# A change to a kernel

A Trainium2 kernel in raw Bass. Each change is traced through the code before it is run; then its result is given, and at the end why.

## The inputs

From the reference program:

~~~python
kernel_name = 'mk_gps_d2_gnn_r32_a1d1ba'
~~~

The reference program's inputs, by name, type and shape:

~~~text
x: float32 [3125, 256]
src: int32 [50000]
dst: int32 [50000]
edge_attr_3: float32 [50000, 3]
L0_gnn_W: float32 [256, 256]
L0_gnn_a_src: float32 [8, 32]
L0_gnn_a_dst: float32 [8, 32]
L0_gnn_edge_W: float32 [256, 3]
L0_gnn_edge_b: float32 [256]
L0_gnn_bias: float32 [256]
L0_mix_wq: float32 [256, 256]
L0_mix_wk: float32 [256, 256]
L0_mix_wv: float32 [256, 256]
L0_mix_wo: float32 [256, 256]
L0_mix_bo: float32 [256]
L0_mix_ln_k_g: float32 [64]
L0_mix_ln_k_b: float32 [64]
L0_mix_ln_v_g: float32 [64]
L0_mix_ln_v_b: float32 [64]
L0_ffn_gate_w: float32 [256, 8]
L0_ffn_gate_b: float32 [8]
L0_ffn_w1: float32 [8, 256, 1024]
L0_ffn_b1: float32 [8, 1024]
L0_ffn_w2: float32 [8, 1024, 256]
L0_ffn_b2: float32 [8, 256]
L1_gnn_W1: float32 [256, 512]
L1_gnn_att_src1: float32 [4, 128]
L1_gnn_att_dst1: float32 [4, 128]
L1_gnn_b1: float32 [512]
L1_gnn_W2: float32 [512, 256]
L1_gnn_att_src2: float32 [1, 256]
L1_gnn_att_dst2: float32 [1, 256]
L1_gnn_b2: float32 [256]
L1_mix_W_qkv: float32 [256, 384]
L1_mix_W_out: float32 [128, 256]
L1_mix_b_out: float32 [256]
L1_ffn_router_w: float32 [32, 256]
L1_ffn_router_b: float32 [32]
L1_ffn_W1: float32 [32, 256, 64]
L1_ffn_b1: float32 [32, 64]
L1_ffn_W2: float32 [32, 64, 256]
L1_ffn_b2: float32 [32, 256]
~~~

## The kernel

This version passes the check below. Parts that the changes do not touch are left out, as marked.

~~~python
from contextlib import ExitStack
import concourse.bass as bass
from concourse import mybir
F32 = mybir.dt.float32
BF16 = mybir.dt.bfloat16
I32 = mybir.dt.int32
FP8 = mybir.dt.float8e4
ALU = mybir.AluOpType
ACT = mybir.ActivationFunctionType
AX = mybir.AxisListType.X
P = 128
N = 3125
D = 256
E = 50000
# ... lines 15 to 18 left out
EB = 256
NB = -(-E // EB)
W = NB + NT - 1
SUB = EB // P
WS = W * SUB
# ... lines 24 to 28 left out
H0, DH0 = 8, 32
MH, MD = 4, 64
# ... lines 31 to 37 left out
WSP = 448
C0, C1, C2 = 16, 32, 112
ROW0 = H0 * (DH0 + 1)
# ... lines 41 to 43 left out
EARLY = {H1: 56, 1: 52}
STAGED_BLOCKS = [b for b in range(NB) if b % 10 in (2, 5, 8)]
RING = 37
AT_SLOT, AT_COUNT = 32, 64
KQ = 5
EARLY0 = 26
HELD_AT = 5120
PEN_AT = {H0: 9900, H1: 10300, 1: 3100}
class Program:
    def __init__(self, nc, stack):
        self.nc, self.stack, self.used = nc, stack, []
    def sbuf(self, name, shape, dt=F32):
        return self.stack.enter_context(self.nc.sbuf_tensor(name, shape, dt))
    def dram(self, name, shape, dt=F32):
        return self.nc.dram_tensor(name, shape, dt, kind="Internal").ap()
class Stage:
    def __init__(self, prog, name):
        self.prog, self.nc, self.name = prog, prog.nc, name
# ... lines 62 to 64 left out
    def sem(self, name):
        s = self.nc.alloc_semaphore(f"{self.name}_{name}")
        self.sems.append(s)
        return s
    def sem_sw(self, name):
        return self.nc.alloc_semaphore(f"{self.name}_{name}")
    def sbuf(self, name, shape, dt=F32):
        return self.stack.enter_context(self.nc.sbuf_tensor(f"{self.name}_{name}", shape, dt))
    def psum(self, name, shape, dt=F32):
# ... lines 74 to 89 left out
        self.prog.used = self.sems
# ... lines 91 to 99 left out
    return engine.bass.Fori(first, last, engines=[engine.engine], head_slot={engine.engine: 0})
class Steps:
    def __init__(self, engine, sem):
        self.engine, self.sem, self.n = engine, sem, 0
# ... lines 104 to 115 left out
    part = slice(c * U, (c + 1) * U)
# ... lines 117 to 128 left out
    part = slice(c * U, (c + 1) * U)
# ... lines 130 to 133 left out
    part = slice(c * U, (c + 1) * U)
# ... lines 135 to 139 left out
def items_project_l0(prog, K, A):
    with Stage(prog, "items") as st:
# ... lines 142 to 154 left out
        count = st.sbuf("count", [P, NT - 1])
# ... lines 156 to 198 left out
        s_xn, s_across, s_xt, s_h, s_hout, s_adout, s_one, s_table = (
# ... lines 200 to 206 left out
        s_count = st.sem("count")
        s_total = st.sem("total")
        s_gather = st.sem_sw("gather")
        s_rows = st.sem("rows")
# ... lines 211 to 221 left out
        block = st.block()
# ... lines 223 to 293 left out
        def _(pool):
# ... lines 295 to 308 left out
            for c in range(WC):
                at = [bass.IndirectOffsetOnAxis(ap=b_col[:, c, a:a + 1], axis=0) for a in range(3)]
# ... lines 311 to 318 left out
            def step(ins):
                n[0] += 1
                ins.then_inc(s_dve, 1)
                dve.wait_ge(s_dve, n[0])
# ... lines 323 to 424 left out
def order_edges(prog, K, A):
    SLOTS = NB * EB
    L = SLOTS // P
    dst = A["dst"].rearrange("b e -> (b e)")
    with Stage(prog, "order") as st:
        here = K.xn[:, 0:2, :].rearrange("p t d -> p (t d)")[:, 0:L].bitcast(I32)
        after = K.xn[:, 2:4, :].rearrange("p t d -> p (t d)")[:, 0:L].bitcast(I32)
# ... lines 432 to 441 left out
        hot = st.sbuf("hot", [P, P])
        count = st.sbuf("count", [P, P])
# ... lines 444 to 447 left out
        pairs = K.arena_a[:, 0:2 * L].bitcast(I32).rearrange("p (j a) -> p j a", a=2)
# ... lines 449 to 455 left out
        s_hot, s_mm, s_used, s_rank, s_step, s_split = (st.sem(n) for n in ("hot", "mm", "used", "rank", "step", "split"))
        block = st.block()
# ... lines 458 to 468 left out
        def _(pool):
# ... lines 470 to 476 left out
            with pool.If(unsorted > 0):
                pool.wait_ge(s_copy, 48)
                for turn, (pi, ai, po, ao) in enumerate(((A["pair"], A["attr_rows"], K.pair_a, K.attr_a),
# ... lines 480 to 484 left out
                    with pool.Fori(0, L) as b:
                        pool.wait_ge(s_used, 2 * L * turn + L + b + 1)
                        pool.nop(nofuse=True)
                        pool.dma_start(pair[:, :], pi[bass.ds(b * P, P), :]).then_inc(s_read, 16)
                        pool.dma_start(attr[:, :], ai[bass.ds(b * P, P), :]).then_inc(s_load, 16)
# ... lines 490 to 492 left out
                        at = bass.IndirectOffsetOnAxis(ap=rank[:, 0:1], axis=0)
                        pool.indirect_dma_start(po, at, pair[:, :], None).then_inc(s_sent, 16)
                        pool.indirect_dma_start(ao, at, attr[:, :], None).then_inc(s_sent, 16)
                        pool.wait_ge(s_sent, 32 * (L * turn + b + 1))
                        pool.nop(nofuse=True).then_inc(s_step, 1)
                pool.dma_start(pairs, K.pair_b.rearrange("(p j) a -> p j a", p=P)).then_inc(s_load, 16)
# ... lines 499 to 508 left out
        def _(pe):
# ... lines 510 to 514 left out
            with pe.If(unsorted > 0):
                with pe.Fori(0, 4 * L) as b:
                    pe.wait_ge(s_hot, b + 1)
# ... lines 518 to 521 left out
        def _(dve):
            dve.wait_ge(s_in, 64)
            dve.tensor_tensor(falls, here, after, ALU.is_gt).then_inc(s_dve, 1)
# ... lines 525 to 530 left out
            with dve.If(unsorted > 0):
                def one_hot(turn, b, n):
# ... lines 533 to 540 left out
                    dve.tensor_scalar(hot[:, :], digit_id[:, :], digit[:, 0:1], None, ALU.is_equal).then_inc(s_hot, 1)
                    dve.wait_ge(s_mm, n + 1)
                dve.sem_inc(s_used, 1)
# ... lines 544 to 570 left out
                for a in range(2):
                    dve.tensor_copy(planes[:, a, :].bitcast(I32), pairs[:, :, a]).then_inc(s_split, 1)
# ... lines 573 to 576 left out
def early_terms(K):
    n = 2 * SUB * H0
    fits = (WSP - WS) // (2 * SUB) + (K.al.shape[1] - WSP * H0) // n
    far = NT * 2 * D
    return K.al[:, WS * H0:WS * H0 + fits * n], K.arena_a[:, far:far + (EARLY0 - fits) * n]
# ... lines 582 to 584 left out
def linear_attention_l0(prog, K, A):
    with Stage(prog, "mix0") as st:
        GS, QR = 2 * SUB, 3
        kv = K.arena_a[:, 0:NT * 2 * D].rearrange("p (t d) -> p t d", t=NT)
        flat = K.xn[:, :, :].rearrange("p t d -> p (t d)")
        square = flat[:, 0:U * 2 * D].rearrange("p (t d) -> p t d", t=U)
        rows = flat[:, U * 2 * D:U * 2 * D + QR * GS * (ROW0 + H0)].rearrange("p (q k r) -> p q k r", q=QR, k=GS)
        terms = [home.rearrange("p (g k h) -> p g k h", k=GS, h=H0) for home in early_terms(K)]
# ... lines 593 to 598 left out
        groups = U * 2 * MH
        gsum = st.sbuf("gsum", [P, groups])
        gmean = st.sbuf("gmean", [P, groups])
        gsq = st.sbuf("gsq", [P, groups])
        gstd = st.sbuf("gstd", [P, groups])
        grstd = st.sbuf("grstd", [P, groups])
# ... lines 605 to 608 left out
        by_head = [part[:, :, :, 0:DH0] for part in near_h]
        feats = K.tab0[:, :, :].rearrange("p t (h r) -> p t h r", h=H0)[:, :, :, 0:DH0]
        home = NT * 3 * (D + H0) // 2
        temps = [flat[:, n * U * D:(n + 1) * U * D] for n in range(2)] + [K.arena_a[:, home + n * U * D:home + (n + 1) * U * D] for n in range(2)]
# ... lines 613 to 616 left out
        part_is = st.sbuf("part_is", [R, 3])
        rest = st.sbuf("rest", [P, NT, H0])
        HB = NB // 2
        block_i = flat[0:HB, 0:2 * EB].rearrange("p (c e) -> p c e", c=2)
        block_f = flat[0:HB, 2 * EB:4 * EB].rearrange("p (c e) -> p c e", c=2)
# ... lines 622 to 628 stand in the diff
        ps_m = st.psum("ps_m", [P, 2, 512])
        s_gath, gathered = K.gath, list(K.gathered)
        s_kept = [st.sem(f"kept{q}") for q in range(QR)]
        s_w, s_kv, s_kvout, s_dve, s_cen, s_sq, s_var, s_std, s_norm = (
            st.sem(n) for n in ("w", "kv", "kvout", "dve", "cen", "sq", "var", "std", "norm"))
# ... lines 634 to 637 left out
        block = st.block()
        @block.sync
        def _(sp):
            sp.dma_start(block_i.bitcast(I32), K.src_s.rearrange("(c p) e -> p c e", c=2)).then_inc(s_block, 16)
# ... lines 642 to 647 left out
            sp.dma_start(wot[:, :, :], A["m0_wot"].rearrange("(k p) n -> p k n", p=P)).then_inc(s_w, 16)
            sp.dma_start(wq[:, :, :], A["m0_wq"].rearrange("(k p) n -> p k n", p=P)).then_inc(s_w, 16)
            sp.dma_start(enc_w[:, :], A["g0_enc"]).then_inc(s_encw, 16)
            load_rows(sp, s_bias, bias[:, 0, :], A["g0_b"])
            load_rows(sp, s_bias, bias[:, 1, :], A["m0_bo"])
# ... lines 653 to 659 stand in the diff
                sp.wait_ge(s_kept[q], 32 * len(range(q, EARLY0, QR)))
        @block.gpsimd
# ... lines 662 to 674 stand in the diff
            for c in range(2):
                for k in range(SUB):
                    ins = pe.transpose(ps_m[:, 0, (c * SUB + k) * HB:(c * SUB + k + 1) * HB], block_f[:, c, k * P:(k + 1) * P], K.ident[0:HB, 0:HB])
            ins.then_inc(s_cols, 1)
            pe.wait_ge(s_wkv, 16 * 2)
# ... lines 680 to 706 left out
        def _(act):
            def tile_out(t):
                act.wait_ge(s_kv, t + 1)
                act.activation(kv[:, t, :], ps_kv[:, t % 4, :], ACT.Copy).then_inc(s_kvout, 1)
# ... lines 711 to 719 left out
            def middle(u):
                act.wait_ge(s_rest, u + 1)
                act.activation(by_head[1][:, u * U:(u + 1) * U], temps[u % 4], ACT.Copy).then_inc(s_round, 1)
            def low(u):
                act.wait_ge(s_lower, u + 1)
                act.activation(by_head[2][:, u * U:(u + 1) * U], temps[u % 4], ACT.Copy).then_inc(s_low, 1)
            act.wait_ge(s_c, 1)
            for u in range(NT // U):
                t = slice(u * U, (u + 1) * U)
                act.activation(by_head[0][:, t], feats[:, t], ACT.Copy).then_inc(s_round, 1)
# ... lines 730 to 732 left out
            middle(4)
            for u in range(1, 5):
                low(u)
        @block.vector
        def _(dve):
# ... lines 738 to 743 stand in the diff
            step(dve.tensor_tensor(index[far], index[far], ahead[far], ALU.subtract))
            dve.tensor_scalar(K.window[AT_COUNT:AT_COUNT + 32, :], index[AT_COUNT:AT_COUNT + 32], 1.0, None, ALU.add)
            step(dve.tensor_scalar(laps[far], index[far], float(RING), None, ALU.is_ge))
# ... lines 747 to 755 stand in the diff
            for c in range(NT // U):
                part = kv[:, c * U:(c + 1) * U, :].rearrange("p t (g d) -> p (t g) d", d=MD)
                view = kv[:, c * U:(c + 1) * U, :].rearrange("p t (a h d) -> p t a h d", a=2, h=MH)
                dve.wait_ge(s_kvout, (c + 1) * U)
                step(dve.tensor_reduce(gsum[:, :], part, AX, ALU.add))
                step(dve.tensor_scalar(gmean[:, :], gsum[:, :], 1.0 / MD, None, ALU.mult))
                dve.tensor_tensor(part, part, gmean[:, :].unsqueeze(2).broadcast_to([P, groups, MD]), ALU.subtract).then_inc(s_cen, 1)
# ... lines 763 to 770 left out
                step(dve.tensor_tensor(part, part, grstd[:, :].unsqueeze(2).broadcast_to([P, groups, MD]), ALU.mult))
# ... lines 772 to 784 left out
            dve.tensor_copy(kvo[:, :, :], ps_m[:, :, 0:D]).then_inc(s_kvos, 1)
# ... lines 786 to 803 left out
            split3(step, [near_h[c][:, :, :, DH0] for c in range(3)], K.att_n[:, :, H0:2 * H0], [rest[:, :, :]] * 2)
# ... lines 805 to 815 left out
        for q in range(QR):
            K.gathered[q] += 16 * GS * len(range(q, EARLY0, QR))
def edge_scores_l0(prog, K, A):
    H, C = H0, C0
    with Stage(prog, "score0") as st:
        G, Q, U2, QR = 2, 5, 2, 6
        GS = G * SUB
        R = ENC_ROWS
# ... lines 824 to 832 stand in the diff
        rows = K.arena_b[:, 0:QR * GS * (ROW0 + H)].rearrange("p (q k r) -> p q k r", q=QR, k=GS)
        ps_en = st.psum("ps_en", [P, U2, 512])
# ... lines 835 to 850 stand in the diff
        block = st.block()
        @block.sync
        def _(sp):
            def load(g):
                q = g % Q
                if g >= Q:
                    sp.wait_ge(s_hot, g - Q + 1)
                    sp.wait_ge(s_en, G * (g - Q + 1))
                planes = K.edge_rows[g:g + 1, :].rearrange("g (m a e) -> g m a e", m=G, a=2)[:, :, 0, :]
                sp.dma_start(rel[:, q, :].rearrange("p (m e) -> p m e", m=G),
                             planes.partition_broadcast(P).rearrange("p g m e -> p (g m) e")).then_inc(s_load[q], 16)
                sp.dma_start(attr[:, q, :], bass.AP(tensor=K.attr_parts.tensor, offset=g * (G * EB), ap=[[0, 3], [W * EB, R // 3], [1, G * EB]])).then_inc(s_load[q], 16)
# ... lines 863 to 870 stand in the diff
            for g in range(groups):
                for n in range(due(g), due(g + 1)):
# ... lines 873 to 880 stand in the diff
            st.clear_stale(pool)
# ... lines 882 to 892 stand in the diff
            pe.wait_ge(s_one, 1)
            with aligned(pe, 0, turns) as i:
                for q in range(Q):
                    g = i * Q + q
                    pe.wait_ge(s_hot, g + 1)
                    for m in range(G):
                        w = g * G + m
                        window = pe.value_load(K.window[0:1, bass.ds(w, 1)], min_val=0, max_val=NT - 1)
                        edges = [slice(m * EB + s * P, m * EB + (s + 1) * P) for s in range(SUB)]
                        pe.wait_ge(s_prod, w + 1)
                        for s in range(SUB):
                            ins = pe.matmul(ps_en[:, m, s * D:(s + 1) * D], lhsT=attr[:, q, edges[s]], rhs=K.enc_rows[:, :], start=True, stop=True)
                        ins.then_inc(s_en, 1)
                        for s in range(SUB):
                            for c in range(3):
                                ins = pe.matmul(ps_hd[:, m, s, 0:D + H], lhsT=hot[:, q, edges[s]],
                                                rhs=near[:, window, c, :], start=(c == 0), stop=(c == 2))
                        ins.then_inc(s_hd, 1)
        @block.scalar
        def _(act):
            def encode(i, q):
                for m in range(G):
                    w = (i * Q + q) * G + m
# ... lines 916 to 931 stand in the diff
                g = i * Q + q
                dve.wait_ge(s_load[q], 32 * (i + 1))
                dve.wait_ge(s_hd, G * g + G)
                dve.tensor_scalar(hot[:, q, :], rel[:, q, :], K.iota_part[:, 0:1], None, ALU.is_equal).then_inc(s_hot, 1)
            def scores(i, q, m):
                w = (i * Q + q) * G + m
# ... lines 938 to 947 stand in the diff
                    if q + 2 < Q:
                        one_hot(i, q + 2)
                    elif not tail:
# ... lines 951 to 956 stand in the diff
            one_hot(0, 0)
            one_hot(0, 1)
# ... lines 959 to 971 stand in the diff
            view = K.al[:, 0:WSP * H].rearrange("p (c j h) -> p j c h", c=C, h=H)
            dve.memset(turned[:, J - spare_rows:, C - 1, :] if J >= spare_rows else turned[:, :, C - spare_rows // J:, :], -BIG)
            for j in range(J):
                n = -(-(WS - j) // J)
                ins = dve.scalar_tensor_tensor(turned[:, j, 0:n, :], view[:, j, 0:n, :], NEG_SLOPE, view[:, j, 0:n, :], ALU.mult, ALU.max)
            ins.then_inc(s_fin, 1)
            dve.wait_ge(s_fin, 2)
        for q in range(QR):
            K.gathered[q] += 16 * GS * len(range(q, late, QR))
def gather_rows(pool, K, column, table, rows, units, s_free):
    Q = rows.shape[1]
    for n, unit in enumerate(units):
# ... lines 984 to 986 left out
        for s in range(SUB):
            pool.indirect_dma_start(rows[:, q, s, :], None, table,
                                    bass.IndirectOffsetOnAxis(ap=column[:, unit * SUB + s:unit * SUB + s + 1], axis=0)).then_inc(K.gath[q], 16)
def store_rows(queue, K, kept, first, rows, count, s_free):
    Q = rows.shape[1]
    for n in range(count):
        q = n % Q
        queue.wait_ge(K.gath[q], K.gathered[q] + 16 * SUB * (n // Q + 1))
        queue.dma_start(kept[(first + n) * EB:(first + n + 1) * EB, :].rearrange("(s p) r -> p s r", p=P),
                        rows[:, q, :, :]).then_inc(s_free[q], 16)
    for q in range(Q):
        queue.wait_ge(s_free[q], 16 * len(range(q, count, Q)))
# ... lines 999 to 1001 left out
def edge_scores_l1(prog, K, name, H, C, RW, table, kept, A):
    with Stage(prog, name) as st:
        G, Q, QL = 2, 5, 10
        GS = G * SUB
        T3 = NT + 3
        TN = NT + 1
        al = K.al[:, 0:WS * H].rearrange("p (s h) -> p s h", h=H)
        flat = K.xn[:, :, :].rearrange("p t d -> p (t d)")
        hot_bits = st.sbuf("hot", [P, QL, G * EB], BF16)
        hot = hot_bits[:, :, :].bitcast(FP8).rearrange("p q (m a e) -> p q m a e", m=G, a=2)
        spare = K.arena_a[:, K.arena_a.shape[1] - WS * T3 // 2:] if H == 1 else K.arena_b[:, 0:WS * T3 // 2]
        pick = spare.bitcast(BF16).rearrange("p (k n) -> p k n", n=T3)
        at = WS * H1
        cols = 3 * TN if H == 1 else H * T3
        prod = flat[:, at:at + Q * GS * cols].rearrange("p (q k n) -> p q k n", q=Q, k=GS)
# ... lines 1017 to 1030 left out
        s_terms, s_turn, s_near, s_mm, s_prod, s_red, s_fin = (
            st.sem(n) for n in ("terms", "turn", "near", "mm", "prod", "red", "fin"))
# ... lines 1033 to 1035 left out
        L = WSP // C * P
# ... lines 1037 to 1042 left out
        block = st.block()
        @block.sync
        def _(sp):
# ... lines 1046 to 1048 left out
            with aligned(sp, 0, turns) as i:
                for q in range(QL):
                    g = i * QL + q
                    sp.wait_ge(s_mm, g + 1)
                    sp.dma_start(hot_bits[:, q, :], K.hots[bass.ds(g * P, P), :]).then_inc(s_load[q], 16)
# ... lines 1054 to 1066 left out
        def _(pe):
            pe.sem_inc(s_mm, QL)
# ... lines 1069 to 1076 left out
            for g in range(W // G):
                    q = g % QL
                    pe.wait_ge(s_load[q], 16 * (g // QL + 1))
                    pe.wait_ge(s_prod, g + 1)
# ... lines 1081 to 1172 left out
def segment_softmax(prog, K, name, H, C, keep_max=None, RW=0, table=None, kept=None, A=None):
    J = WSP // C
    R, L = C * H, J * P
    G = 4 if J % 4 == 0 else 2
    with Stage(prog, name) as st:
        al = K.al[:, 0:WSP * H].rearrange("p (s h) -> p s h", h=H)
# ... lines 1179 to 1197 left out
        early, late = (EARLY[H], len(staged) - EARLY[H]) if table is not None else (0, 0)
# ... lines 1199 to 1209 left out
        block = st.block()
# ... lines 1211 to 1295 left out
        def _(dve):
            n = [0]
            def step(ins):
                n[0] += 1
                ins.then_inc(s_step, 1)
                dve.wait_ge(s_step, n[0])
# ... lines 1302 to 1306 left out
            for d, (out, reset, data, last) in enumerate(((run[:, :], pen_p, score[:, :], L - 1),
# ... lines 1308 to 1315 left out
                flat = [ends_row[:, d, a, :, :].rearrange("p h c -> p (h c)")[:, order] for a in range(2)]
# ... lines 1317 to 1333 left out
def aggregate(prog, K, name, H, RW, table, kept, acc, extra):
    X = extra.shape[2]
    B = 1 if RW <= 512 else 2
    part = -(-(RW + X) // B)
    with Stage(prog, name) as st:
        U2, QH, J = 4, 5, J1
        QS, QD = 3, 7
        size = SUB * B * part
        HALF = 1 if B > 1 else SUB
        al = K.al[:, 0:WS * H].rearrange("p (s h) -> p s h", h=H)
# ... lines 1344 to 1348 left out
        hot = st.sbuf("hot", [P, QH, SUB, P])
        ps = st.psum("ps", [P, U2, B, 512])
        s_gath, gathered = K.gath, list(K.gathered)
        s_rows = [st.sem(f"rows{q}") for q in range(QS)]
        s_ready, s_act, s_sum, s_acc, s_pad, s_one, s_away = (st.sem(n) for n in ("ready", "act", "sum", "acc", "pad", "one", "away"))
        by_act = HALF == SUB
        AHEAD = 3
        if by_act:
            away = st.sbuf("away", [P, 2, SUB, P])
            one = st.sbuf("one", [P, 1])
        direct = [w for w in range(W) if w not in STAGED]
        rows, landed = {}, {}
# ... lines 1361 to 1367 left out
        block = st.block()
# ... lines 1369 to 1387 left out
        def _(act):
# ... lines 1389 to 1400 left out
            for w in range(W):
# ... lines 1402 to 1405 left out
                if HALF < SUB:
                    for h in range(H):
                        cols = rows[w][:, 1, h * (RW // H):(h + 1) * (RW // H)]
# ... lines 1409 to 1426 left out
        def _(dve):
            def message(i, j):
# ... lines 1429 to 1432 left out
                sem, at, per_turn = landed[j]
# ... lines 1434 to 1437 left out
            def add(i, j):
                w = i * J + j
                window = dve.value_load(K.window[0:1, bass.ds(w, 1)], min_val=0, max_val=NT - 1)
# ... lines 1441 to 1461 left out
def aggregate_blocks(prog, K, table, kept, acc, extra):
    RW, X = D + 1, extra.shape[2]
    QM, QH, U2, QS, LEAD, AHEAD, J = 5, 5, 4, 4, 6, 3, J1
    with Stage(prog, "sum_h1") as st:
        al = K.al[:, 0:WS].rearrange("p (s h) -> p s h", h=1)
        home = NT * acc.shape[2]
        home += home % 2
        ring = K.wide[:, home:home + RING * SUB * RW].rearrange("p (q s r) -> p q s r", q=RING, s=SUB)
        at = WSP * 3
        message_rows = K.al[:, at:at + QM * SUB * (RW + X)].rearrange("p (q s r) -> p q s r", q=QM, s=SUB)
        hot = st.sbuf("hot", [P, QH, SUB, P])
        away = st.sbuf("away", [P, 2, SUB, P])
        one = st.sbuf("one", [P, 1])
        ps = st.psum("ps", [P, U2, 512])
        s_gath, gathered = K.gath, list(K.gathered)
        QG = len(s_gath)
        s_rows = [st.sem(f"rows{q}") for q in range(QS)]
        s_block, s_ready, s_act, s_sum, s_acc, s_one, s_away = (st.sem(n) for n in ("block", "ready", "act", "sum", "acc", "one", "away"))
# ... lines 1480 to 1487 left out
        block = st.block()
        @block.sync
        def _(sp):
            n = 0
            for b in range(NB):
                while n < len(STAGED_BLOCKS) and STAGED_BLOCKS[n] <= b + LEAD:
                    at = STAGED_BLOCKS[n]
                    if at >= RING:
                        sp.wait_ge(s_ready, free_after(at))
                    sp.dma_start(ring[:, at % RING, :, :], kept[n * EB:(n + 1) * EB, :].rearrange("(s p) r -> p s r", p=P)).then_inc(s_rows[n % QS], 16)
                    n += 1
                sp.wait_ge(*landed[b])
                sp.sem_inc(s_block, 1)
        @block.gpsimd
        def _(pool):
            st.clear_stale(pool)
            for n, b in enumerate(direct):
                if b >= RING:
                    pool.wait_ge(s_ready, free_after(b))
                if n >= QG:
                    pool.wait_ge(s_gath[n % QG], gathered[n % QG] + 16 * SUB * (n // QG))
                for k in range(SUB):
                    pool.indirect_dma_start(ring[:, b % RING, k, :], None, table,
                                            bass.IndirectOffsetOnAxis(ap=K.src_block[:, b * SUB + k:b * SUB + k + 1], axis=0)).then_inc(s_gath[n % QG], 16)
        @block.scalar
        def _(act):
            def one_hot(w):
# ... lines 1515 to 1520 left out
                act.activation(hot[:, w % QH, :, :], away[:, w % 2, :, :], ACT.Relu, bias=one[:, 0:1], scale=-1.0).then_inc(s_act, 1)
            act.wait_ge(s_one, 1)
            for w in range(AHEAD):
                one_hot(w)
            for w in range(W):
# ... lines 1526 to 1529 left out
                act.activation(message_rows[:, w % QM, :, RW:RW + X], extra[:, w * SUB:(w + 1) * SUB, :], ACT.Copy).then_inc(s_act, 1)
# ... lines 1531 to 1542 left out
        def _(dve):
            def message(i, j):
                w = i * J + j
                slot = dve.value_load(K.window[AT_SLOT:AT_SLOT + 1, bass.ds(w, 1)], min_val=0, max_val=RING - 1)
                count = dve.value_load(K.window[AT_COUNT:AT_COUNT + 1, bass.ds(w, 1)], min_val=1, max_val=NB)
                dve.wait_ge(s_block, count)
                dve.tensor_tensor(message_rows[:, j % QM, :, 0:RW], ring[:, slot, :, :],
                                  al[:, bass.ds(w * SUB, SUB), :].broadcast_to([P, SUB, RW]), ALU.mult).then_inc(s_ready, 1)
            def add(i, j):
                w = i * J + j
                window = dve.value_load(K.window[0:1, bass.ds(w, 1)], min_val=0, max_val=NT - 1)
                dve.wait_ge(s_sum, w + 1)
                dve.wait_ge(s_acc, w + 1)
                dve.tensor_tensor(acc[:, window, :], acc[:, window, :], ps[:, j % U2, 0:RW + X], ALU.add).then_inc(s_acc, 1)
            dve.memset(one[:, :], 1.0).then_inc(s_one, 1)
# ... lines 1558 to 1572 left out
def aggregate_l0(prog, K):
    H, acc = H0, K.acc0
    R = DH0 + 1
    with Stage(prog, "sum0") as st:
        Q, U2, J = 10, 4, 20
        AHEAD = 4
        al = K.al[:, 0:WS * H].rearrange("p (s h) -> p s h", h=H)
        rows = K.xn[:, :, :].rearrange("p t d -> p (t d)")[:, 0:Q * SUB * ROW0].rearrange("p (q s r) -> p q s r", q=Q, s=SUB)
# ... lines 1581 to 1583 left out
        hot = st.sbuf("hot", [P, Q, SUB, P])
        away = st.sbuf("away", [P, 2, SUB, P])
        one = st.sbuf("one", [P, 1])
        ps = st.psum("ps", [P, U2, 512])
        s_zero = st.sem("zero")
        s_rows = [st.sem(f"rows{q}") for q in range(Q)]
        s_one, s_away, s_hot, s_hot2, s_msg0, s_msg1, s_sum, s_acc = (st.sem(n) for n in ("one", "away", "hot", "hot2", "msg0", "msg1", "sum", "acc"))
        turns = W // J
        block = st.block()
        @block.sync
        def _(sp):
# ... lines 1595 to 1602 stand in the diff
            def distance(i, n):
                w, d = i * J + by_act[n], i * NA + n
                act.wait_ge(s_hot, d + 1)
                for s in range(SUB):
                    ins = act.activation(away[:, n % 2, s, :], K.iota_row[:, :], ACT.Abs, bias=K.rel_col[:, bass.ds(w * SUB + s, 1)], scale=-1.0)
                ins.then_inc(s_away, 1)
            def one_hot(i, n):
# ... lines 1610 to 1613 left out
                act.activation(hot[:, j % Q, :, :], away[:, n % 2, :, :], ACT.Relu, bias=one[:, 0:1], scale=-1.0).then_inc(s_hot, 1)
            act.sem_inc(s_hot, 2)
            act.wait_ge(s_one, 1)
# ... lines 1617 to 1626 left out
        def _(pool):
            st.clear_stale(pool)
            with aligned(pool, 0, turns) as i:
                for j in range(J):
                    w, q = i * J + j, j % Q
                    pool.wait_ge(s_rows[q], 16 * (i * (J // Q) + j // Q + 1))
# ... lines 1633 to 1637 left out
        def _(pe):
            pe.sem_inc(s_sum, Q)
            with aligned(pe, 0, turns) as i:
                for j in range(J):
                    w, q, u = i * J + j, j % Q, j % U2
                    if j in made:
                        pe.wait_ge(s_hot, i * len(by_act) + made[j] + 3)
                    else:
                        pe.wait_ge(s_hot2, i * len(by_dve) + by_dve.index(j) + 1)
# ... lines 1647 to 1653 left out
        def _(dve):
            def message(i, j):
                w, q = i * J + j, j % Q
                dve.wait_ge(s_rows[q], 16 * (i * (J // Q) + j // Q + 1))
# ... lines 1658 to 1665 left out
            def add(i, j):
                w, u = i * J + j, j % U2
                window = dve.value_load(K.window[0:1, bass.ds(w, 1)], min_val=0, max_val=NT - 1)
                dve.wait_ge(s_sum, w + 1 + Q)
                dve.wait_ge(s_acc, w + U2)
                dve.tensor_tensor(acc[:, window, :], acc[:, window, :], ps[:, u, 0:ROW0], ALU.add).then_inc(s_acc, 1)
            dve.sem_inc(s_acc, U2)
            dve.memset(one[:, :], 1.0).then_inc(s_one, 1)
# ... lines 1674 to 1690 left out
def first_best(dve, step, logits, bias, code, EX, tmp, best, hot, pick):
    shape = [P, NT, EX]
# ... lines 1693 to 1706 left out
def finish_route_l0(prog, K, A):
    FAR = 1.0e6
    with Stage(prog, "route0") as st:
# ... lines 1710 to 1719 left out
        logits, tmp, hot, before, placed = (st.sbuf(n, [P, NT, E0]) for n in ("logits", "tmp", "hot", "before", "placed"))
# ... lines 1721 to 1725 left out
        s_joined, s_var, s_std, s_rstd, s_xn, s_turn, s_xt = (st.sem(n) for n in ("joined", "var", "std", "rstd", "xn", "turn", "xt"))
        ps_c = st.psum("ps_c", [P, 2, 512])
        s_w, s_const, s_logits, s_dve, s_hot, s_count = (st.sem(n) for n in ("w", "const", "logits", "dve", "hot", "count"))
# ... lines 1729 to 1731 left out
        block = st.block()
# ... lines 1733 to 1755 left out
        def _(pe):
# ... lines 1757 to 1774 left out
            flat = hot[:, :, :].rearrange("p t e -> p (t e)")
# ... lines 1776 to 1789 left out
            def step(ins):
                n[0] += 1
                ins.then_inc(s_dve, 1)
                dve.wait_ge(s_dve, n[0])
# ... lines 1794 to 1832 left out
def experts_l0(prog, K, A):
    FC = F0 // P
    M = -(-CAP // P)
    size = [min(P, CAP - m * P) for m in range(M)]
    with Stage(prog, "moe0") as st:
        a = K.arena_a
        w1, w2 = expert_weights_l0(K)
        at = 4 * F0 + 2 * FC * D
        rows = [a[:, at + e * M * D:at + (e + 1) * M * D].rearrange("p (m d) -> p m d", m=M) for e in range(2)]
# ... lines 1842 to 1849 left out
        T3, QR, LAG = NT + 3, 8, 3
# ... lines 1851 to 1854 left out
        hot = hot_bits.bitcast(FP8)
        groups = W // 2
# ... lines 1857 to 1859 left out
        s_pick, s_picks, s_hot = st.sem("pick"), st.sem_sw("picks"), st.sem("hot")
# ... lines 1861 to 1864 left out
        block = st.block()
# ... lines 1866 to 1962 left out
def join_project_l1(prog, K, A):
# ... lines 1964 to 1966 left out
    with Stage(prog, "join0") as st:
# ... lines 1968 to 1984 left out
        s_w, s_wa, s_dve, s_one, s_mul, s_scaled, s_var, s_std, s_rstd = (
            st.sem(n) for n in ("w", "wa", "dve", "one", "mul", "scaled", "var", "std", "rstd"))
        s_xn, s_turn, s_xt, s_h, s_a, s_row, s_att = (st.sem(n) for n in ("xn", "turn", "xt", "h", "a", "row", "att"))
        block = st.block()
# ... lines 1989 to 2111 left out
def linear_attention_l1(prog, K, A):
    KD = LH * LD
    with Stage(prog, "mix1") as st:
# ... lines 2115 to 2117 left out
        RW = H1 * (DH1 + 1)
# ... lines 2119 to 2123 left out
        G = -(-N // 512)
# ... lines 2125 to 2137 left out
        block = st.block()
# ... lines 2139 to 2222 left out
def self_weights(dve, act_exp, step, K, acc_den, kept, has, H, t):
    own, m, top, f1, f2, u, den = (t[n] for n in ("own", "m", "top", "f1", "f2", "u", "den"))
    shape = [P, NT, H]
# ... lines 2226 to 2242 left out
def middle_l1(prog, K, A):
    R = DH1 + 1
    HW = H1 * DH1
    with Stage(prog, "mid1") as st:
# ... lines 2247 to 2262 left out
        s_one, s_weights = st.sem("one"), st.sem("weights")
        h2 = K.tab2
        block = st.block()
# ... lines 2266 to 2338 left out
            def step(ins):
                n[0] += 1
                ins.then_inc(s_dve, 1)
                dve.wait_ge(s_dve, n[0])
# ... lines 2343 to 2362 left out
def finish_route_l1(prog, K, A):
    with Stage(prog, "route1") as st:
# ... lines 2365 to 2369 left out
        shape = [P, NT, E1]
# ... lines 2371 to 2377 left out
        logits, tmp, hot, total = (K.al[:, k * WIDE:(k + 1) * WIDE].rearrange("p (t e) -> p t e", e=E1) for k in range(4))
        upto, before, placed = (K.arena_b[:, k * WIDE:(k + 1) * WIDE].rearrange("p (t e) -> p t e", e=E1) for k in range(3))
# ... lines 2380 to 2383 left out
        which = st.sbuf("which", [P, T1])
# ... lines 2385 to 2389 left out
        s_w, s_const, s_logits, s_dve, s_hot, s_count, s_slot = (st.sem(n) for n in ("w", "const", "logits", "dve", "hot", "count", "slot"))
        s_sent = st.sem_sw("sent")
        halves = ((0, 512), (512, WIDE))
        block = st.block()
# ... lines 2394 to 2411 left out
        def _(pe):
# ... lines 2413 to 2429 left out
            flat = hot.rearrange("p t e -> p (t e)")
# ... lines 2431 to 2492 left out
def experts_l1(prog, K, A):
    with Stage(prog, "moe1") as st:
        Q, U2 = 4, 2
        sizes = {"rows": D, "w": 2 * F1 + D, "xs_t": 2 * P, "h_t": P, "y": D}
        at, tile = 0, {}
# ... lines 2498 to 2500 left out
        rows, w, xs_t, h_t, y = tile.values()
# ... lines 2502 to 2506 left out
        s_b, s_one, s_t, s_xt, s_h, s_ht, s_y, s_yb = (st.sem(n) for n in ("b", "one", "t", "xt", "h", "ht", "y", "yb"))
        turns = T1 // Q
        block = st.block()
# ... lines 2510 to 2560 left out
        def _(act):
# ... lines 2562 to 2569 left out
            def turn(i, tail=False):
                for q in range(Q):
# ... lines 2572 to 2579 left out
                    act.activation(h_t[0:F1, q, :], ps_h[0:F1, q % U2, 0:P], ACT.Relu, bias=b1[:, bass.ds(expert, 1)]).then_inc(s_ht, 1)
# ... lines 2581 to 2584 left out
        def _(dve):
# ... lines 2586 to 2606 left out
            dve.sem_inc(s_xt, U2)
            dve.sem_inc(s_yb, U2)
            dve.memset(h_t[F1:F1 + 1, :, :], 1.0).then_inc(s_one, 1)
# ... lines 2610 to 2617 left out
        def _(pool):
            st.clear_stale(pool)
            with pool.Fori(0, turns) as i:
                for q in range(Q):
# ... lines 2622 to 2624 left out
                    pool.dma_start(K.y_slots1[bass.ds(j * P, P), :], y[:, q, :]).then_inc(s_out[q], 16)
            for q in range(Q):
                pool.wait_ge(s_out[q], 16 * turns)
def combine_l1(prog, K, out):
    with Stage(prog, "join1") as st:
# ... lines 2630 to 2632 left out
        block = st.block()
        @block.gpsimd
        def _(pool):
            st.clear_stale(pool)
            for t in range(NT):
                pool.indirect_dma_start(y[:, t, :], None, K.y_slots1, bass.IndirectOffsetOnAxis(ap=K.slot_to[:, t:t + 1], axis=0)).then_inc(s_y[t // U], 16)
# ... lines 2639 to 2663 left out
    for H, C, RW, table, kept, acc in ((H1, C1, H1 * (DH1 + 1), K.table1, K.kept1, K.acc1),
                                       (1, C2, D + 1, K.table2, K.kept2, K.acc2)):
# ... lines 2666 to 2679 left out
def build(nc, A, out):
    with ExitStack() as stack:
        prog = Program(nc, stack)
        K = Keep()
        K.x = prog.sbuf("x", [P, NT, D])
        K.wide = prog.sbuf("wide", [P, NT * 526 + NT * D + 2 * NPAD])
        K.arena_a = K.wide[:, 0:NT * 526]
        K.xn = K.wide[:, NT * 526:NT * (526 + D)].rearrange("p (t d) -> p t d", t=NT)
        K.xn_t = K.wide[:, NT * (526 + D):].rearrange("p (k n) -> p k n", k=2)
        K.ident = prog.sbuf("ident", [P, P])
        K.iota_row = prog.sbuf("iota_row", [P, P])
        K.iota_part = prog.sbuf("iota_part", [P, 1])
        K.eps = prog.sbuf("eps", [P, 1])
        K.enc_rows = prog.sbuf("enc_rows", [ENC_ROWS, D], BF16)
        K.src_col = prog.sbuf("src_col", [P, WS], I32)
        K.rel_col = prog.sbuf("rel_col", [P, WS])
        K.last_col = prog.sbuf("last_col", [P, WS])
        K.hi_col = prog.sbuf("hi_col", [P, WS], BF16)
        K.window = prog.sbuf("window", [P, W], I32)
        K.src_block = prog.sbuf("src_block", [P, NB * SUB], I32)
        K.src_s = prog.dram("src_s", [NB, EB], I32)
        K.dst_s = prog.dram("dst_s", [NB, EB], I32)
        K.attr_s = prog.dram("attr_s", [3 * NB, EB])
        K.pair_a, K.pair_b = (prog.dram(f"pair_{n}", [NB * EB, 2], I32) for n in "ab")
        K.attr_a, K.attr_b = (prog.dram(f"attr_{n}", [NB * EB, 3]) for n in "ab")
        K.slots1 = prog.dram("slots1", [T1 * P, D])
        K.y_slots1 = prog.dram("y_slots1", [T1 * P, D])
        K.expert_at = prog.sbuf("expert_at", [P, T1], I32)
        K.slots = prog.dram("slots", [E0 * CAP, D])
        K.key_flat = prog.dram("key_flat", [WS * P + 2])
        K.attr_parts = prog.dram("attr_parts", [ENC_ROWS // 3, W * EB], BF16)
# ... lines 2711 to 2717 stand in the diff
        K.al = prog.sbuf("al", [P, WSP * (2 * H1 + 1)])
        K.slot_to = prog.sbuf("slot_to", [P, NT], I32)
        K.slot_from = prog.sbuf("slot_from", [P, NT], I32)
        K.gate = prog.sbuf("gate", [P, NT])
        K.y_slots = prog.dram("y_slots", [E0 * CAP, D])
        K.table1 = prog.dram("table1", [NPAD, H1 * (DH1 + 1)])
        K.table2 = prog.dram("table2", [NPAD, D + 1])
        K.hots = prog.dram("hots", [W // 2 * P, 2 * EB], BF16)
        K.picks = prog.dram("picks", [P, WS * (NT + 3)], BF16)
        K.kept1 = prog.dram("kept1", [len(STAGED) * EB, H1 * (DH1 + 1)])
        K.kept2 = prog.dram("kept2", [len(STAGED_BLOCKS) * EB, D + 1])
        width = H1 * (DH1 + 1) + H1 + 1
        K.acc1 = K.arena_a[:, 0:NT * (width + width % 2)].rearrange("p (t c) -> p t c", t=NT)
        K.acc2 = K.arena_a[:, 0:NT * (D + 3)].rearrange("p (t c) -> p t c", t=NT)
        K.tab2 = K.arena_b[:, 0:NT * (D + 1)].rearrange("p (t c) -> p t c", t=NT)
        K.att_n = prog.sbuf("att_n", [P, NT, 2 * H0])
        K.mix = prog.sbuf("mix", [P, 2, D])
        K.gath = [nc.alloc_semaphore(f"gath{q}") for q in range(8)]
        K.gathered = [0] * 8
# ... lines 2737 to 2784 left out
~~~

## The check

Each version is built for the chip and then run in the instruction-level simulator with its race detector on. The run must end, and the outputs must be finite and agree with the reference within bounds. A version can fail by a data race, a semaphore race, a deadlock, NaN or inf, wrong values, a read of memory that it has not written, or a refusal by the build. The simulator fills memory that was never written with NaN and refuses most reads of bytes that still belong to an earlier tile.

## Change 1, to the kernel above

~~~diff
--- before.py
+++ after.py
@@ -622,7 +622,7 @@
         ahead = flat[:, 4 * EB:4 * EB + W]
         index = flat[:, 5 * EB:5 * EB + W]
         laps = flat[:, 6 * EB:6 * EB + W]
-        s_block, s_index, s_cast, s_cols = (st.sem(n) for n in ("block", "index", "cast", "cols"))
+        s_block, s_index, s_cast, s_cols, s_listed = (st.sem(n) for n in ("block", "index", "cast", "cols", "listed"))
         s_encw, s_round, s_rest, s_lower, s_low = (st.sem(n) for n in ("encw", "round", "rest", "lower", "low"))
         ps_kv = st.psum("ps_kv", [P, 4, 512])
         ps_c = st.psum("ps_c", [P, 2, 512])
@@ -653,7 +653,7 @@
             for g in range(EARLY0):
                 q = g % QR
                 sp.wait_ge(s_gath[q], gathered[q] + 16 * GS * (g // QR + 1))
-                sp.dma_start(K.edge_h0[g * GS * P:(g + 1) * GS * P, :].rearrange("(k p) r -> p k r", p=P),
+                sp.dma_start(K.edge_h0[EB + g * GS * P:EB + (g + 1) * GS * P, :].rearrange("(k p) r -> p k r", p=P),
                              rows[:, q, :, 0:ROW0]).then_inc(s_kept[q], 16)
                 sp.dma_start(terms[0][:, g, :, :] if g < half else terms[1][:, g - half, :, :], rows[:, q, :, ROW0:ROW0 + H0]).then_inc(s_kept[q], 16)
             for q in range(QR):
@@ -662,13 +662,14 @@
         def _(pool):
             st.clear_stale(pool)
             pool.iota(index, [[1, W]], base=0, channel_multiplier=0, allow_small_or_imprecise_dtypes=True).then_inc(s_index, 1)
+            pool.wait_ge(s_listed, 1)
             for g in range(EARLY0):
                 q = g % QR
                 if g >= QR:
                     pool.wait_ge(s_kept[q], 32 * (g // QR))
                 for k in range(GS):
                     pool.indirect_dma_start(rows[:, q, k, :], None, K.table0[:, :],
-                                            bass.IndirectOffsetOnAxis(ap=K.src_col[:, g * GS + k:g * GS + k + 1], axis=0)).then_inc(s_gath[q], 16)
+                                            bass.IndirectOffsetOnAxis(ap=K.src_block[:, g * GS + k:g * GS + k + 1], axis=0)).then_inc(s_gath[q], 16)
         @block.tensor
         def _(pe):
             pe.wait_ge(s_cast, 1)
@@ -738,6 +739,9 @@
             step = Steps(dve, s_dve)
             dve.wait_ge(s_block, 16)
             dve.tensor_copy(block_f, block_i.bitcast(I32)).then_inc(s_cast, 1)
+            dve.wait_ge(s_cols, 1)
+            dve.tensor_copy(K.src_block[:, :].rearrange("e (c p k) -> e c p k", c=2, k=SUB),
+                            ps_m[:, 0, 0:NB * SUB].rearrange("e (c k p) -> e c p k", c=2, k=SUB)).then_inc(s_listed, 1)
             dve.wait_ge(s_index, 1)
             far = slice(0, P)
             step(dve.tensor_copy(ahead[far], K.window[far, :]))
@@ -747,9 +751,6 @@
             for lap in range(2, (NB - 1) // RING + 1):
                 step(dve.scalar_tensor_tensor(laps[far], index[far], float(lap * RING), laps[far], ALU.is_ge, ALU.add))
             step(dve.scalar_tensor_tensor(K.window[AT_SLOT:AT_SLOT + 32, :], laps[AT_SLOT:AT_SLOT + 32], -float(RING), index[AT_SLOT:AT_SLOT + 32], ALU.mult, ALU.add))
-            dve.wait_ge(s_cols, 1)
-            step(dve.tensor_copy(K.src_block[:, :].rearrange("e (c p k) -> e c p k", c=2, k=SUB),
-                                 ps_m[:, 0, 0:NB * SUB].rearrange("e (c k p) -> e c p k", c=2, k=SUB)))
             dve.wait_ge(s_w, 16 * 6)
             dve.wait_ge(s_bias, 32)
             step(dve.tensor_tensor(bias[:, 0, :], bias[:, 0, :], bias[:, 1, :], ALU.add))
@@ -824,9 +825,12 @@
         al = K.al[:, 0:WS * H].rearrange("p (s h) -> p s h", h=H)
         near = near_parts(K)[0]
         flat = K.xn[:, :, :].rearrange("p t d -> p (t d)")
-        al2 = flat[:, 0:WS * H].rearrange("p (s h) -> p s h", h=H)
-        enc = flat[:, WS * H:WS * H + U2 * SUB * ROW0].rearrange("p (u n) -> p u n", u=U2)
-        prod = flat[:, WS * H + U2 * SUB * ROW0:WS * H + 2 * U2 * SUB * ROW0].rearrange("p (u n) -> p u n", u=U2)
+        at = (1 + NB) * SUB * H
+        of_block = flat[:, 0:at].rearrange("p (b n) -> p b n", b=1 + NB)
+        enc = flat[:, at:at + U2 * SUB * ROW0].rearrange("p (u n) -> p u n", u=U2)
+        at += U2 * SUB * ROW0
+        wide = SUB * H * (DH0 + 2)
+        prod = flat[:, at:at + U2 * wide].rearrange("p (u k r) -> p u k r", u=U2, r=DH0 + 2)
         rel = st.sbuf("rel", [P, Q, G * EB], BF16)
         hot = st.sbuf("hot", [P, Q, G * EB], BF16)
         attr = st.sbuf("attr", [R, Q, G * EB], BF16)
@@ -835,16 +839,23 @@
         ps_hd = st.psum("ps_hd", [P, U2, SUB, 512])
         s_load = [st.sem(f"load{q}") for q in range(Q)]
         s_gath, gathered = K.gath, list(K.gathered)
-        s_hot, s_fin, s_copied, s_one, s_en, s_hd, s_enc, s_prod, s_red = (
-            st.sem(n) for n in ("hot", "fin", "copied", "one", "en", "hd", "enc", "prod", "red"))
+        s_hot, s_fin, s_one, s_en, s_hd, s_enc, s_prod, s_red = (
+            st.sem(n) for n in ("hot", "fin", "one", "en", "hd", "enc", "prod", "red"))
         s_kept = [st.sem(f"kept{q}") for q in range(QR)]
         turns = W // (G * Q)
         groups = turns * Q
-        LATE = 2
-        late = groups - EARLY0
-        terms = [home.rearrange("p (s h) -> p s h", h=H) for home in early_terms(K)]
+        pairs = NB // 2
+        late = pairs - EARLY0
+        homes = early_terms(K)
+        s_home, s_known, s_src, s_late = (st.sem(n) for n in ("home", "known", "src", "late"))
+        BEHIND = 2
         def due(g):
-            return max(0, g) * late // groups
+            return min(late, max(0, g) * late // (groups - 9))
+        def known_by(g):
+            return G * (EARLY0 + due(g - 1) - BEHIND)
+        at += U2 * wide
+        joined = next(w for w in range(0, W, G) if w + G > known_by(w // G))
+        deferred = flat[:, at:at + (W - joined) * SUB * H].rearrange("p (w n) -> p w n", n=SUB * H)
         L = WSP // C * P
         pen = K.arena_a[0:C * H, PEN_AT[H]:PEN_AT[H] + L // 2 + 1].bitcast(BF16)[:, 0:L + 1]
         s_pen = st.sem("pen")
@@ -863,8 +874,16 @@
             def keep(n):
                 g, q = EARLY0 + n, n % QR
                 sp.wait_ge(s_gath[q], gathered[q] + 16 * GS * (n // QR + 1))
-                sp.dma_start(K.edge_h0[g * GS * P:(g + 1) * GS * P, :].rearrange("(k p) r -> p k r", p=P),
+                sp.dma_start(of_block[:, 1 + g * G:1 + (g + 1) * G, :].rearrange("p b n -> p (b n)").rearrange("p (k h) -> p k h", h=H),
+                             rows[:, q, :, ROW0:ROW0 + H]).then_inc(s_kept[q], 16)
+                sp.dma_start(K.edge_h0[EB + g * GS * P:EB + (g + 1) * GS * P, :].rearrange("(k p) r -> p k r", p=P),
                              rows[:, q, :, 0:ROW0]).then_inc(s_kept[q], 16)
+                if n >= BEHIND:
+                    known(n - BEHIND)
+            def known(n):
+                sp.wait_ge(s_kept[n % QR], 32 * (n // QR + 1))
+                sp.sem_inc(s_known, G)
+            sp.sem_inc(s_known, EARLY0 * G)
             for g in range(Q):
                 load(g)
             sp.dma_start(pen, bass.AP(tensor=K.pen.tensor, offset=0, ap=[[L, C], [0, H], [1, L + 1]])).then_inc(s_pen, 16)
@@ -873,8 +892,8 @@
                     keep(n)
                 if g + Q < groups:
                     load(g + Q)
-            for q in range(QR):
-                sp.wait_ge(s_kept[q], 16 * len(range(q, late, QR)))
+            for n in range(late - BEHIND, late):
+                known(n)
             sp.wait_ge(s_pen, 16)
         @block.gpsimd
         def _(pool):
@@ -882,11 +901,10 @@
             for n in range(late):
                 g, q = EARLY0 + n, n % QR
                 if n >= QR:
-                    pool.wait_ge(s_copied, n - QR + 1)
-                    pool.wait_ge(s_kept[q], 16 * (n // QR))
+                    pool.wait_ge(s_kept[q], 32 * (n // QR))
                 for k in range(GS):
                     pool.indirect_dma_start(rows[:, q, k, :], None, K.table0[:, :],
-                                            bass.IndirectOffsetOnAxis(ap=K.src_col[:, g * GS + k:g * GS + k + 1], axis=0)).then_inc(s_gath[q], 16)
+                                            bass.IndirectOffsetOnAxis(ap=K.src_block[:, g * GS + k:g * GS + k + 1], axis=0)).then_inc(s_gath[q], 16)
         @block.tensor
         def _(pe):
             pe.sem_inc(s_hd, G * Q)
@@ -916,16 +934,32 @@
                     act.wait_ge(s_en, w + 1)
                     act.activation(enc[:, m, :].rearrange("p (k r) -> p k r", r=DH0 + 1)[:, :, 0:DH0],
                                    ps_en[:, m, :].rearrange("p (k d) -> p k d", d=DH0), ACT.Relu).then_inc(s_enc, 1)
-            def sources(n):
-                g, q = EARLY0 + n, n % QR
-                act.wait_ge(s_gath[q], gathered[q] + 16 * GS * (n // QR + 1))
-                act.activation(al2[:, g * GS:(g + 1) * GS, :], rows[:, q, :, ROW0:ROW0 + H], ACT.Copy).then_inc(s_copied, 1)
+                    if w < joined + U2:
+                        act.wait_ge(s_red, w + 1)
+                    if w < joined:
+                        act.activation(prod[:, m, :, DH0 + 1], terms_of(w), ACT.Copy).then_inc(s_src, 1)
+                    elif w < joined + U2:
+                        act.activation(prod[:, m, :, DH0 + 1], of_block[:, 0, :], ACT.Copy).then_inc(s_src, 1)
+            def terms_of(w):
+                count = act.value_load(K.window[AT_COUNT:AT_COUNT + 1, w:w + 1], min_val=1, max_val=NB)
+                act.wait_ge(s_known, count)
+                return of_block[:, count, :]
+            here = SUB * H
+            for home in homes:
+                end = here + home.shape[1]
+                act.activation(flat[:, here:end], home, ACT.Copy).then_inc(s_home, 1)
+                here = end
+            act.wait_ge(s_home, 1 + len(homes))
+            w = joined
             for g in range(groups):
                 encode(g // Q, g % Q)
-                for n in range(due(g - LATE), due(g - LATE + 1)):
-                    sources(n)
-            for n in range(due(groups - LATE), late):
-                sources(n)
+                if g == joined // G:
+                    act.sem_inc(s_src, W - joined - U2)
+                while w < W and joined <= w < known_by(g) and w < G * g:
+                    act.activation(deferred[:, w - joined, :], terms_of(w), ACT.Copy).then_inc(s_late, 1)
+                    w += 1
+            for w in range(w, W):
+                act.activation(deferred[:, w - joined, :], terms_of(w), ACT.Copy).then_inc(s_late, 1)
         @block.vector
         def _(dve):
             def one_hot(i, q):
@@ -938,10 +972,11 @@
                 dve.wait_ge(s_hd, w + 1 + G * Q)
                 dve.wait_ge(s_enc, w + 1)
                 dve.wait_ge(s_red, w + 1)
-                dve.tensor_tensor(prod[:, m, :].rearrange("p (s d) -> p s d", s=SUB), enc[:, m, :].rearrange("p (s d) -> p s d", s=SUB),
-                                  ps_hd[:, m, :, 0:ROW0], ALU.mult).then_inc(s_prod, 1)
+                dve.tensor_tensor(prod[:, m, :, 0:DH0 + 1].rearrange("p (s h) r -> p s h r", s=SUB), enc[:, m, :].rearrange("p (s h r) -> p s h r", s=SUB, h=H),
+                                  ps_hd[:, m, :, 0:ROW0].rearrange("p s (h r) -> p s h r", h=H), ALU.mult).then_inc(s_prod, 1)
                 dve.wait_ge(s_prod, w + 1 + U2)
-                dve.tensor_reduce(al[:, bass.ds(w * SUB, SUB), :], prod[:, m, :].rearrange("p (s h r) -> p s h r", s=SUB, h=H),
+                dve.wait_ge(s_src, w + 1)
+                dve.tensor_reduce(al[:, bass.ds(w * SUB, SUB), :].rearrange("p s h -> p (s h)"), prod[:, m, :, :],
                                   AX, ALU.add).then_inc(s_red, 1)
             def turn(i, tail=False):
                 for q in range(Q):
@@ -951,6 +986,7 @@
                         one_hot(i + 1, q + 2 - Q)
                     for m in range(G):
                         scores(i, q, m)
+            dve.memset(of_block[:, 0, :], 0.0).then_inc(s_home, 1)
             dve.sem_inc(s_prod, U2)
             dve.sem_inc(s_red, U2)
             dve.memset(enc.rearrange("p u (k r) -> p (u k) r", r=DH0 + 1)[:, :, DH0:DH0 + 1], 1.0).then_inc(s_one, 1)
@@ -959,13 +995,10 @@
             with aligned(dve, 0, turns - 1) as i:
                 turn(i)
             turn(turns - 1, tail=True)
-            dve.wait_ge(s_copied, late)
             dve.wait_ge(s_red, W + U2)
-            here = 0
-            for part in terms:
-                dve.tensor_tensor(al[:, here:here + part.shape[1], :], al[:, here:here + part.shape[1], :], part, ALU.add)
-                here += part.shape[1]
-            dve.tensor_tensor(al[:, here:, :], al[:, here:, :], al2[:, here:, :], ALU.add).then_inc(s_fin, 1)
+            dve.wait_ge(s_late, W - joined)
+            tail = al[:, joined * SUB:, :].rearrange("p (w s) h -> p w (s h)", s=SUB)
+            dve.tensor_tensor(tail, tail, deferred, ALU.add).then_inc(s_fin, 1)
             dve.wait_ge(s_fin, 1)
             J, spare_rows = WSP // C, WSP - WS
             turned = flat[:, 0:WSP * H].rearrange("p (j c h) -> p j c h", c=C, h=H)
@@ -1595,8 +1628,9 @@
             with aligned(sp, 0, turns) as i:
                 for j in range(J):
                     w, q = i * J + j, j % Q
+                    count = sp.value_load(K.window[AT_COUNT:AT_COUNT + 1, bass.ds(w, 1)], min_val=1, max_val=NB)
                     sp.wait_ge(s_sum, w + 1)
-                    sp.dma_start(rows[:, q, :, :], K.edge_h0[bass.ds(w * EB, EB), :].rearrange("(s p) r -> p s r", p=P)).then_inc(s_rows[q], 16)
+                    sp.dma_start(rows[:, q, :, :], K.edge_h0[bass.ds(count * EB, EB), :].rearrange("(s p) r -> p s r", p=P)).then_inc(s_rows[q], 16)
         @block.scalar
         def _(act):
             NA = len(by_act)
@@ -2711,7 +2745,7 @@
         K.edge_rows = prog.dram("edge_rows", [W // 2, 2 * 2 * EB], BF16)
         K.pen = prog.dram("pen", [WSP * P + 1], BF16)
         K.table0 = prog.dram("table0", [NPAD, ROW0 + H0])
-        K.edge_h0 = prog.dram("edge_h0", [W * EB, ROW0])
+        K.edge_h0 = prog.dram("edge_h0", [(1 + NB) * EB, ROW0])
         K.arena_b = prog.sbuf("arena_b", [P, NT * H0 * (DH0 + 1)])
         K.tab0 = K.arena_b[:, :].rearrange("p (t r) -> p t r", t=NT)
         K.acc0 = K.arena_a[:, 0:NT * H0 * (DH0 + 1)].rearrange("p (t r) -> p t r", t=NT)
~~~

### Trace

1. Hunks in order.
- mix0: new `s_listed`; `K.edge_h0` stores move by `EB`.
- mix0 pool waits on `s_listed` and gathers by `K.src_block`.
- mix0 dve: the `K.src_block` copy out of `ps_m` moves earlier.
- score0: new layout of `flat` (`of_block`, `enc`, wider `prod`, `deferred`); semaphores home, known, src and late replace copied.
- score0 sp: `keep` issues two DMAs, and `known` publishes blocks.
- score0 pool: free wait becomes 32 per round.
- score0 act: source terms go into column 33 of `prod`, later ones into `deferred`.
- score0 dve: memset, 34-wide reduce, tail add.
- sum0: sp loads `edge_h0` by block count; the tensor has `(1 + NB) * EB` rows.

2. Constants. NB = 196, NT = 25, W = 220, SUB = 2, ROW0 = 264, G = 2, groups = 110, pairs = 98, late = 72. `due(g)` = min(72, 72g//101). `known_by(g)` = 48 + 2·due(g-1). At g = 77: due(76) = 54, so 156, and w + G = 156 is not above it. At g = 78: due(77) = 54, and 158 > 156. For g = 75 and 76 the sides are equal. So joined = 156.

3. Does `flat` hold this? It has 6400 elements. `of_block` is 197·16 = 3152; `enc` 1056 ends at 4208; `prod` 2·544 ends at 5296; `deferred` 64·16 = 1024 ends at 6320. It fits with 80 elements left, inside an allocation that does not grow.

4. `K.src_block` in mix0. The transposes put block c·98+p, half k, at column (c·2+k)·98+p of bank 0. The copy sends it to c·196+2p+k, which is block·2+k. The chain is sp load, `s_block`, cast, `s_cast`, PE, `s_cols`, copy, `s_listed`, pool. The PE transposes come before `pe.wait_ge(s_wkv, 16 * 2)`, so nothing in the chain waits for the gathers. The copy has no own wait now, but no later printed dve line in this stage reads `K.src_block`. A later PE write to `ps_m` follows dve steps behind the copy in a strict FIFO engine; those PE lines are left out.

5. Do the mix0 rows overlap the scratch? With U = 5, `rows` starts at 2560 and the scratch `block_i` to `laps` ends at 1536+220. They are disjoint.

6. `edge_h0` indices. Pair g writes rows 256+512g up to 256+512(g+1). Block b therefore begins at (1+b)·256. The count in `K.window` is w - window + 1 = b+1, so sum0 reads count·256. For count 196 the end is 197·256, the tensor's end. The first 256 rows are never written, and `min_val=1` keeps readers off them. All stores are waited for: mix0 by its last `s_kept` waits, score0 by `known`.

7. Early terms. The two homes are 832 elements together (26 pairs of 32, by the definition of `early_terms`), copied to `flat[16:848]`, which is blocks 1 to 52 of `of_block`. The first late pair, g = 26, writes 53 and 54. There is no overlap and no hole. `s_home` gets one increment from dve and two from act, and the wait asks for all 3, so no subset meets it.

8. Ring of six. `keep` puts 32 on `s_kept[q]`; pool waits 32·(n//6), which needs both DMAs complete. `known(n)` waits 32·(n//6+1), and round n+6 cannot start its DMAs before pool has seen the earlier full count. Both in-flight DMAs share a semaphore, but only their full sum is used.

9. `s_known`. It starts at 52; `keep(2)` publishes pair 26, giving 54. The last `keep(71)` publishes n = 69, then the two trailing calls reach 52 + 144 = 196. Act's largest count is 196, so the final waits are met.

10. Can act and sp block each other? Suppose act is at group g. Earlier groups are finished, so sp has passed `load(g+4)` and does every keep below due(g+1) before `load(g+5)` asks for `s_en` of group g. Published is then at least 48 + 2·due(g+1), or the initial 52. Act asks for at most 2g+2, within `known_by(g)` for g < 78. At g = 0 it asks 2; at g = 50, 102 against 48+2·due(49) = 116; at g = 77, 156 against 156. Pool depends only on `s_kept`. No cycle exists.

11. Deferred items. At g = 78, w = 156 is not below 156. At g = 79, known_by = 158 and items 156 and 157 run. At g = 109 the bound is 192; the trailing loop takes the rest. `s_late` ends at 64, the number that dve waits for. Those reads of `of_block` are finished before `turned` overwrites `flat[0:3584]`.

12. `prod` column 33. Act waits `s_red >= w+1`, so the reduce of item w-2 is complete before its slot is overwritten. Dve writes columns 0 to 32 only, so the bytes are disjoint. Dve then waits `s_prod` and `s_src` before the reduce. Items 156 and 157 put zeros from block 0 in slots 0 and 1, which persist for 158 to 219. The reduce takes [P,16,34] to [P,16]; the multiply has three free dims. Both are legal.

13. The question on `s_src`: `act.sem_inc(s_src, W - joined - U2)` adds 62 after the two zero activations, with no wait before it. The total is 158 + 62 = 220, as needed. Could the 62 land before item 157's activation completes and let `dve.wait_ge(s_src, 158)` through? The Trainium skill's PSUM page separates sequencer-only increments from engine completion and says such an increment is not a completion signal. The other printed `sem_inc` lines stand at a stream's head or behind a wait. If it is treated as sequencer-only, this is a semaphore race. In time, item 157's reduce follows a multiply of 528 elements that starts after `s_enc`, while the zero copy is 16 elements issued right behind that encode, so the values stay right. How `sem_inc` is ordered in the act stream is not settled by the printed lines.

14. Tail. Only rows 312 to 439 of `al` get `deferred`; earlier rows got their term in the reduce. Every item receives its term once. Item order within blocks matches `K.src_block`. `sp.value_load` and `act.value_load` read a row written in mix0, whole stages before.

15. Weighing: indices, space, counts and progress agree. The riskiest access is the dve read of `prod` column 33 for items 156 and 157, guarded by `dve.wait_ge(s_src, w + 1)` and open only if the bulk increment overtakes the activations. The forecast leans to a pass, with a semaphore race as the main alternative.

Verdict before the run: it passes the check (chance of passing: 60 in 100).

### Result

The version failed with a semaphore race.

~~~text
SemaphoreRace: DVE (I-35966) waits for semaphore $209 score0_src >= 157, which can be met by Activation (I-7699) (incremented it to 157) and also by Activation (I-7704) (incremented it to 220): on hardware the wait may pass after either.
~~~

## Trying a fix

Step 13 found this: DVE's wait for `score0_src >= 157` counts item 156's activation (I-7699), but I-7704, the bulk `act.sem_inc` reaching 220, is ordered after neither. Act must first await all 158 activation increments; holding the bulk there keeps the two-slot zero scheme.

~~~diff
--- before.py
+++ after.py
@@ -955,4 +955,5 @@
                 encode(g // Q, g % Q)
                 if g == joined // G:
+                    act.wait_ge(s_src, joined + U2)
                     act.sem_inc(s_src, W - joined - U2)
                 while w < W and joined <= w < known_by(g) and w < G * g:
~~~

The new wait asks for 158, exactly the increments that act's earlier activations make, so it is always met and the added 62 comes after all of them; the total stays 220. Both activations wait only for reductions of items 154 and 155, so no cycle arises. The other new increments, on `s_known`, follow waits or open the stream. A later fault in the tail or in sum0 may still have been hidden. Chance of passing: 86 in 100.

The patched version passed the check.

The run confirms that ordering the 62 after all 158 counted increments closes the race and that no hidden fault fails the check; the patched version was not run on a chip. It cures the fault and keeps every new path, giving up Act's freedom to pass the bulk increment before its copies finish.

"Both activations wait only for reductions" is too narrow: `act.wait_ge(s_en, w + 1)` also precedes each copy in Act's stream.

## Why change 1 failed

An increment that a wait did not count, but that could help meet it in place of a counted one, must come after that wait, or after the increments that it counted; the message applies this rule. The Trainium skill's PSUM page supports only that the bulk `sem_inc` can land before the copies complete: a sequencer-only increment follows dispatch, not completion. Before the change `al2` was guarded by `dve.wait_ge(s_copied, late)`, a full total of increments attached to the copies.

On a chip the wait would lose its meaning. Whether column 33 is read too early is not run: the reduce also follows the multiply, which waits on `s_enc`, so stale data is possible by rule but unlikely in time.

The trace in hindsight. Step 13 found the line and called it a semaphore race "if it is treated as sequencer-only", but then let duration excuse it: "so the values stay right". It also left the treatment of `sem_inc` open, although the PSUM page it cites lists semaphore operations among the sequencer-only instructions. The check lists "a semaphore race" as a failure of its own, and steps 13 and 15 set the unresolved race below a pass.

The step examined only item 157 and its wait for 158; item 156's wait is exposed too. Act's last `act.wait_ge(s_red, w + 1)`, with `dve.sem_inc(s_red, U2)`, proves only 156 reduces, items 0 to 155, so it orders the bulk increment after neither wait. The remark that other `sem_inc` lines stand at a head or behind a wait was the right contrast and should have decided the forecast; the patched version puts this one behind a wait as well.

The counts of steps 2, 10 and 11 recount correctly.

To carry over. For each wait on a running count, check that every increment which it did not count but which could help meet it in place of a counted one, such as a bulk `sem_inc` in place of the remaining per-item ones, is ordered after that wait or after the increments that it counted. Short timing or right values do not close that question.
